# A change to a kernel

A Trainium2 kernel in raw Bass. Each change is traced through the code before it is run; then its result is given, and at the end why.

## The inputs

The reference program's inputs, by name, type and shape:

~~~text
x: float32 [4, 32, 128, 128]
L0_conv_norm1_w: float32 [1]
L0_conv_norm1_b: float32 [1]
L0_conv_Kcw: float32 [1, 32, 32, 17, 2]
L0_conv_Ksw: float32 [32, 1]
L0_conv_Qcw: float32 [1, 32, 32, 17, 2]
L0_conv_Qsw: float32 [32, 1]
L0_conv_Vcw: float32 [1, 32, 32, 17, 2]
L0_conv_Vsw: float32 [32, 1]
L0_conv_Pcw: float32 [32, 1, 64, 33, 2]
L0_conv_Psw: float32 [1, 32]
L0_conv_attn_w: float32 [1]
L0_conv_attn_b: float32 [1]
L0_conv_norm2_w: float32 [1]
L0_conv_norm2_b: float32 [1]
L0_conv_m0cw: float32 [1, 1, 64, 33, 2]
L0_conv_m0sw: float32 [1, 1]
L0_conv_m1cw: float32 [1, 1, 64, 33, 2]
L0_conv_m1sw: float32 [1, 1]
L0_conv_mon_w: float32 [1]
L0_conv_mon_b: float32 [1]
L1_attn_Wq: float32 [128, 128]
L1_attn_Wk: float32 [128, 128]
L1_attn_Wv: float32 [128, 128]
L1_ffn_gate_w: float32 [64, 128]
L1_ffn_gate_b: float32 [64]
L1_ffn_weight1: float32 [64, 129, 512]
L1_ffn_weight2: float32 [64, 513, 128]
~~~

## The kernel

This version passes the check below. Parts that the changes do not touch are left out, as marked.

~~~python
import numpy as np
import concourse.bass as bass
from concourse import mybir
from contextlib import ExitStack
F32 = mybir.dt.float32
ALU = mybir.AluOpType
ACT = mybir.ActivationFunctionType
AX = mybir.AxisListType
B, T, H, W = 4, 32, 128, 128
N = B * T
NH = 32
KY, KX = 64, 33
M = KY * KX
LK, LX = 32, 17
ML = LK * LX
NLC = -(-ML // 128)
NR = 6
MR = M // NR
NQ = 8
GW, GE = 4, 16384
EPS = 1e-5
TOK = H * T
NT = T
D = W
EX, HID, TOPK = 64, 512, 8
EG = 4
NEG = -1e30
SCALE = float(D) ** -0.5
CONST_LAYOUT = [("ident", 128), ("ones", 128), ("group", 128), ("mask", 128), ("fh", 66), ("fwr", 132), ("fwi", 132),
# ... lines 30 to 53 left out
    def __init__(self, eng, sem):
        self.eng, self.sem, self.base, self.n = eng, sem, 0, 0
    def later(self, ins):
        self.n += 1
        ins.then_inc(self.sem, 1)
        self.eng.wait_ge(self.sem, self.base + self.n)
def conv_attn_hybrid(nc, io, out):
    with ExitStack() as ctx:
        def sb(name, shape):
            return ctx.enter_context(nc.sbuf_tensor(name, shape, F32))
        sems = {}
        def sem(name):
            if name not in sems:
                sems[name] = ctx.enter_context(nc.semaphore(name))
            return sems[name]
        CW = sum(w for _, w in CONST_LAYOUT)
        U = sb("U", [128, N, W])
        V = sb("V", [128, 128 * 128])
        A = sb("A", [128, N, 2 * KX])
        Z = sb("Z", [128, 3, M])
        DB = sb("DB", [128, 3, 512])
        CST = sb("CST", [128, CW])
        ST = sb("ST", [128, N, 6])
        MI = sb("MI", [128, 2128])
        PS = ctx.enter_context(nc.psum_tensor("PS", [128, 8, 512], F32))
        e_dram = nc.dram_tensor("e_planes", (NR, NH, 3, MR), F32, kind="Internal").ap()
        x_dram = nc.dram_tensor("x_planes", (NR, N, 3, MR), F32, kind="Internal").ap()
        m_dram = nc.dram_tensor("masks", (B, EX, TOK), F32, kind="Internal").ap()
# ... lines 82 to 85 left out
        ident, ones = cst["ident"], cst["ones"]
        Uf = U[:].rearrange("p n w -> p (n w)")
        Af = A[:].rearrange("p n k -> p (n k)")
        Vn = V[:].rearrange("p (n w) -> p n w", w=W)
        Zk = Z[:].rearrange("p c (k x) -> p c k x", x=KX)
        at = [0]
        def mi(width):
            at[0] += width
            assert at[0] <= 2128
            return MI[:, at[0] - width:at[0]]
        CT = mi(3 * NLC * NH).rearrange("p (c k n) -> p c k n", c=3, k=NLC)
# ... lines 97 to 99 left out
        PAR = {n: par[:, i:i + 1] for i, n in enumerate(
# ... lines 101 to 110 left out
        lay = mi(8)
        WS = mi(8 * 128).rearrange("p (k n) -> p k n", k=8)
        XN = Uf[:, 0:3072].rearrange("p (c i w) -> p c i w", c=3, i=8)
        XQ = Uf[:, 3072:5120].rearrange("p (c i w) -> p c i w", c=2, i=8)
        XE = Uf[:, 0:2 * M].rearrange("p (c m) -> p c m", c=2)
        XEk = Uf[:, 0:2 * M].rearrange("p (c k x) -> p c k x", c=2, x=KX)
        XL = Uf[:, 4224:5312].rearrange("p (c m) -> p c m", c=2)
        XET = Uf[:, 5376:9600].rearrange("p (k n) -> p k n", n=N)
        XLT = Uf[:, 9600:10880].rearrange("p (c k n) -> p c k n", c=2, k=NLC)
        ZP = [Uf[:, o:o + 2048].rearrange("p (n s) -> p n s", n=16) for o in (0, 2048, 5376, 7424)]
        SD = Uf[:, 12928:13952].rearrange("p (n s) -> p n s", n=NH)
        SE = Uf[:, 13952:14976].rearrange("p (n s) -> p n s", n=NH)
        PT = Uf[:, 8448:9472].rearrange("p (g s) -> p g s", g=NQ)
        EB = Uf[:, 9600:12768].rearrange("p (c k m) -> p c k m", c=3, k=3)
        YB = Uf[:, 0:8448].rearrange("p (c b k m) -> p c b k m", c=2, b=B, k=3)
        XR = Af.rearrange("p (c b k m) -> p c b k m", c=2, b=B, k=3)
        SG = Uf[:, 10880:12928].rearrange("p (k n) -> p k n", n=128)
        SG2 = SG[:, 0, :]
        MV = WS[:, 0:2, :].rearrange("p k n -> p (k n)")
        root_args = [rc[:, 0:4], istat[:, 2:3], WS[:, 3, :], WS[:, 5, :], lay[:, 2:3], lay[:, 2:3], WS[:, 3, :]]
        XS = Af[:, 0:M]
        WP = V[0:NH, 0:2 * M].rearrange("p (k x c) -> p k x c", k=KY, c=2)
        QKV = V[0:NH, 4224:7488].rearrange("p (w k x c) -> p w k x c", w=3, k=LK, c=2)
        P3 = V[0:NH, 7488:13824].rearrange("p (k m) -> p k m", k=3)
        CR = V[0:NH, 13824:14368]
        CI = V[0:NH, 14368:14912]
# ... lines 137 to 141 left out
        QT = V[:, 0:TOK]
        KT = V[:, TOK:2 * TOK]
        VV = V[:, 2 * TOK:3 * TOK].rearrange("p (t d) -> p t d", d=D)
        XT = V[:, 3 * TOK:4 * TOK]
        AF = [Af, Z[:].rearrange("p c m -> p (c m)")]
        SR = [Af[:, 0:TOK], Af[:, TOK:2 * TOK]]
        XO = AF[1][:, 0:TOK].rearrange("p (t d) -> p t d", d=D)
        WT3 = AF[1][:, 4096:4096 + 384].rearrange("p (c h) -> p c h", c=3)
        WN3 = AF[1][:, 4480:4864].rearrange("p (c h) -> p c h", c=3)
        PTB = DB
        bmax = AF[1][:, 4864:4880]
        mraw, nmax, rsum, rden = (AF[1][:, 4880 + 2 * i:4882 + 2 * i] for i in range(4))
        gmx = AF[1][:, 4888:4892]
        tkr = AF[1][:, 4896:5024]
        tkn = AF[1][:, 5024:5152]
# ... lines 157 to 163 left out
        NF2, NTR, NIM = 11, 17, 32
        CH = NT * (NT // 4 + 1) // 2
        blocks = [i // 4 + 1 for i in range(NT)]
        first = [sum(blocks[:i]) for i in range(NT)]
        XL2 = V[:, 0:2 * TOK].rearrange("p (t d) -> p t d", d=D)
        XT2 = V[:, 2 * TOK:4 * TOK]
        MN = V[:, 2 * TOK:3 * TOK].rearrange("p (t e) -> p t e", e=2 * EX)
        LG, LR = Af[:, 0:TOK], Af[:, TOK:2 * TOK]
# ... lines 172 to 174 left out
        HB = WS[:, 2, :].rearrange("p (c x) -> p c x", c=2)
        HG = WS[:, 3, :].rearrange("p (c x) -> p c x", c=2)
        OT = WS[:, 4:6, :].rearrange("p k n -> p (k n)").rearrange("p (b e) -> p b e", b=B)
        GZ = WS[:, 6:8, :]
        MTB = Af[0:EX, 0:2 * TOK].rearrange("p (c t) -> p c t", c=2)
        NG = EX // EG
        def sync_l1(sp):
            for b2 in range(2):
                sp.dma_start(gb2[EX * b2:EX * b2 + EX], io["L1_ffn_gate_b"].unsqueeze(1)).then_inc(sem("l1w_in"), 16)
            sp.wait_ge(sem("l1_start"), 1)
            sp.dma_start(B1T, io["L1_ffn_weight1"][:, D, :].rearrange("e (p k) -> p e k", k=4)).then_inc(sem("b1_in"), 16)
# ... lines 186 to 205 left out
        def store(sp, b):
            for h in range(2):
                sp.wait_ge(sem("fin_ready"), 8 * b + 4 * h + 4)
                i = T * b + 16 * h
                sp.dma_start(out_nat[:, i:i + 16, :], U[:, i:i + 16, :]).then_inc(sem("out_done"), 16)
        def tensor_l1(pe):
            pe.wait_ge(sem("l1w_in"), 16 * 7)
            pe.wait_ge(sem("x1_ready"), 16)
            for i in range(3):
                pe.transpose(PS[:, 0, 128 * i:128 * i + 128], WN3[:, i, :], ident)
            pe.transpose(PS[:, 0, 384:384 + EX], gwn, ident[0:EX, 0:EX]).then_inc(sem("wt_mm"), 1)
            pe.wait_ge(sem("wt_ready"), 1)
            with pe.Fori(0, B) as b:
                pe.wait_ge(sem("tokens_ready"), b + 1)
                for g in range(32):
                    if g >= 4:
                        pe.wait_ge(sem(f"pre_ev{g % 2}"), b * 16 + (g - 4) // 2 + 1)
                    if g == 8:
# ... lines 224 to 226 left out
                    k = g % 8
                    if g < 8:
                        for j in range(4):
                            mm = pe.transpose(o[:, 128 * j:128 * j + 128], XO[:, 4 * k + j, :], ident)
                    elif g < 24:
                        mm = pe.matmul(o, WT3[:, g // 8 - 1, :], XT[:, 512 * k:512 * k + 512], start=True, stop=True)
                    else:
                        for j in range(4):
                            mm = pe.matmul(o[:, 128 * j:128 * j + 128], XT[:, 512 * k + 128 * j:512 * k + 128 * j + 128],
                                           WT3[:, 2, :], start=True, stop=True)
                    mm.then_inc(sem("pre_mm"), 1)
                pe.wait_ge(sem("pre_ev0"), b * 16 + 16)
                pe.wait_ge(sem("pre_ev1"), b * 16 + 16)
                def scores(i):
                    for j in range(blocks[i]):
                        c = first[i] + j
                        w = min(512, 128 * (i + 1) - 512 * j)
                        if c >= 3:
                            pe.wait_ge(sem("sc_ev"), b * CH + c - 2)
                        last = j == blocks[i] - 1
                        mm = pe.matmul(PS[:, c % 3, 0:w], QT[:, 128 * i:128 * i + 128], KT[:, 512 * j:512 * j + w], start=True, stop=not last)
                        if last:
                            mm = pe.matmul(PS[:, c % 3, w - 128:w], ident, cst["mask"], start=False, stop=True)
                        mm.then_inc(sem("sc_mm"), 1)
                def turn(i, j):
                    c = first[i] + j
                    if c >= 3:
                        pe.wait_ge(sem(f"t_ev{(c - 3) % 2}"), b * (CH // 2) + (c - 3) // 2 + 1)
                    for k in range(4 * j, min(4 * j + 4, i + 1)):
                        mm = pe.transpose(PS[:, 3 + c % 3, 128 * (k % 4):128 * (k % 4) + 128], SR[i % 2][:, 128 * k:128 * k + 128], ident)
                    mm.then_inc(sem("t_mm"), 1)
                def weigh(i, j):
                    c = first[i] + j
                    pe.wait_ge(sem(f"t_ev{c % 2}"), b * (CH // 2) + c // 2 + 1)
                    if j == 0 and i >= 2:
                        pe.wait_ge(sem("o_ev"), b * NT + i - 1)
                    for k in range(4 * j, min(4 * j + 4, i + 1)):
                        mm = pe.matmul(PS[:, 6 + i % 2, 0:128], PTB[:, c % 3, 128 * (k % 4):128 * (k % 4) + 128], VV[:, k, :],
                                       start=(k == 0), stop=(k == i))
                    mm.then_inc(sem("w_mm"), 1)
                scores(0)
                for i in range(NT):
                    if i + 1 < NT:
                        scores(i + 1)
                    pe.wait_ge(sem("exp_ready"), b * NT + i + 1)
                    turn(i, 0)
                    for j in range(blocks[i]):
# ... lines 274 to 308 left out
            def hidden(g):
                pe.wait_ge(sem(f"ew_in{g % 4}"), 32 * (g // 4 + 1))
                if g >= 2:
                    pe.wait_ge(sem("h_ev"), g - 1)
                for e in range(EG):
                    for k in range(4):
                        mm = pe.matmul(PS[:, g % 2, 16 * e + 4 * k:16 * e + 4 * k + 4], W1B[:, g % 4, e, k:HID:4],
                                       poolT[:, :, EG * g + e], start=True, stop=True)
                mm.then_inc(sem("e1_mm"), 1)
            def result(g):
                pe.wait_ge(sem("hg_ready"), g + 1)
                if g >= 2:
                    pe.wait_ge(sem("ot_ev"), g - 1)
                for e in range(EG):
                    for k in range(4):
                        mm = pe.matmul(PS[:, 2 + g % 2, 4 * e:4 * e + 4], W2B[:, g % 4, e, k, :], HG[:, g % 2, 16 * e + 4 * k:16 * e + 4 * k + 4],
                                       start=(k == 0), stop=(k == 3))
                mm.then_inc(sem("e2_mm"), 1)
# ... lines 327 to 343 left out
                    mm = pe.matmul(PS[:, g % 4, 128 * j:128 * j + 128], MTB[:, b % 2, 512 * (g % 8) + 128 * j:512 * (g % 8) + 128 * j + 128],
                                   outE[:, b, :], start=True, stop=True)
                mm.then_inc(sem("fin_mm"), 1)
        def scalar_l1(act):
            def root8():
                act.wait_ge(sem("var_ready"), 8 + root8.n)
                act.activation(WS[:, 3, :], WS[:, 3, :], ACT.Sqrt).then_inc(sem("root_ready"), 1)
                root8.n += 1
            root8.n = 0
            root8()
            with act.Fori(0, B) as b:
                for g in range(1, 32, 2):
                    k = g % 8
                    act.wait_ge(sem("pre_mm"), b * 32 + g + 1)
                    dst = (XT, QT, KT, V[:, 2 * TOK:3 * TOK])[g // 8][:, 512 * k:512 * k + 512]
                    act.activation(dst, PS[:, g % 4, :], ACT.Copy).then_inc(sem("pre_ev1"), 1)
                for i in range(NT):
                    act.wait_ge(sem("nm_ready"), b * NT + i + 1)
                    s = SR[i % 2][:, 0:128 * (i + 1)]
                    act.activation(s, s, ACT.Exp, scale=SCALE, bias=nmax[:, i % 2:i % 2 + 1],
                                   accum_out=rsum[:, i % 2:i % 2 + 1]).then_inc(sem("exp_ready"), 1)
                    for c in range(first[i], first[i] + blocks[i]):
                        if c % 2:
                            w = min(512, 128 * (i + 1) - 512 * (c - first[i]))
                            act.wait_ge(sem("t_mm"), b * CH + c + 1)
                            if c >= 3:
                                act.wait_ge(sem("w_mm"), b * CH + c - 2)
                            act.activation(PTB[:, c % 3, 0:w], PS[:, 3 + c % 3, 0:w], ACT.Copy).then_inc(sem("t_ev1"), 1)
            root8()
            for q in range(2):
                for g in range(1, 16, 2):
                    act.wait_ge(sem("g_mm"), 24 * q + g + 1)
                    act.activation(XT2[:, 512 * g:512 * g + 512], PS[:, g % 4, :], ACT.Copy).then_inc(sem("g_ev1"), 1)
                act.wait_ge(sem("gm_ready"), q + 1)
                act.activation(LG, LG, ACT.Exp, bias=gmx[:, 0:1], accum_out=gmx[:, 1:2]).then_inc(sem("gexp_ready"), 1)
                for g in range(1, 8, 2):
                    act.wait_ge(sem("g_mm"), 24 * q + 16 + g + 1)
                    act.activation(V[:, 2 * TOK + 512 * g:2 * TOK + 512 * g + 512], PS[:, g % 4, :], ACT.Copy).then_inc(sem("g_ev1"), 1)
            for g in range(NG):
                act.wait_ge(sem("h_ev"), g + 1)
                if g >= 2:
                    act.wait_ge(sem("e2_mm"), g - 1)
                act.activation(HG[:, g % 2, :], HB[:, g % 2, :], ACT.Gelu).then_inc(sem("hg_ready"), 1)
        def vector_l1(dve, st, image_stats, row_moments):
            later = st.later
            def token_norm(ready):
                row_moments()
                m, e, v = WS[:, 0, :], WS[:, 1, :], WS[:, 3, :]
                later(dve.tensor_tensor(v, m, m, ALU.mult))
                later(dve.tensor_tensor(v, e, v, ALU.subtract))
                dve.tensor_scalar(v, v, EPS, None, ALU.add).then_inc(sem("var_ready"), 1)
                dve.wait_ge(sem("root_ready"), ready)
                later(dve.reciprocal(tkr, v))
                later(dve.scalar_tensor_tensor(tkn, m, -1.0, tkr, ALU.mult, ALU.mult))
            for k in range(NIM):
                if k % 2 == 0:
                    dve.wait_ge(sem("x1_ready"), k // 2 + 1)
                ins = image_stats(U, k)
            later(ins)
            token_norm(8)
            dve.wait_ge(sem("wt_mm"), 1)
            dve.tensor_copy(WT3.rearrange("p c h -> p (c h)"), PS[:, 0, 0:384])
            later(dve.memset(GZ, 0.0))
            dve.tensor_copy(GZ[:, 0, 0:EX], PS[:, 0, 384:384 + EX])
            dve.tensor_copy(GZ[:, 1, EX:2 * EX], PS[:, 0, 384:384 + EX]).then_inc(sem("wt_ready"), 1)
            tick = lay[:, 0:1]
            later(dve.memset(tick, 0.0))
            dve.memset(tick, 0.0).then_inc(sem("l1_start"), 1)
            base = st.n
            with dve.Fori(0, B) as b:
                tiles = bass.ts(b, NT)
                dve.tensor_tensor(XO, U[:, tiles, :], tkr[:, tiles].unsqueeze(2).broadcast_to([128, NT, D]), ALU.mult).then_inc(sem("tokens_scaled"), 1)
                dve.wait_ge(sem("tokens_scaled"), b + 1)
                dve.memset(tick, 0.0)
                dve.tensor_tensor(XO, XO, tkn[:, tiles].unsqueeze(2).broadcast_to([128, NT, D]), ALU.add).then_inc(sem("tokens_ready"), 1)
                for g in range(0, 32, 2):
                    k = g % 8
                    dve.wait_ge(sem("pre_mm"), b * 32 + g + 1)
                    dst = (XT, QT, KT, V[:, 2 * TOK:3 * TOK])[g // 8][:, 512 * k:512 * k + 512]
                    dve.tensor_copy(dst, PS[:, g % 4, :]).then_inc(sem("pre_ev0"), 1)
                def take_scores(i):
                    for j in range(blocks[i]):
                        c = first[i] + j
                        w = min(512, 128 * (i + 1) - 512 * j)
                        dve.wait_ge(sem("sc_mm"), b * CH + c + 1)
                        if i >= 2 and j == 0:
                            dve.wait_ge(sem("t_mm"), b * CH + first[i - 1])
                        dve.tensor_scalar(SR[i % 2][:, 512 * j:512 * j + w], PS[:, c % 3, 0:w], 1.0, -3e38, ALU.mult, ALU.max,
                                          accum_out=bmax[:, 8 * (i % 2) + j:8 * (i % 2) + j + 1]).then_inc(sem("sc_ev"), 1)
                    dve.wait_ge(sem("sc_ev"), b * CH + first[i] + blocks[i])
                    dve.tensor_reduce(mraw[:, i % 2:i % 2 + 1], bmax[:, 8 * (i % 2):8 * (i % 2) + blocks[i]], AX.X, ALU.max).then_inc(sem("mr_ready"), 1)
                    dve.wait_ge(sem("mr_ready"), b * NT + i + 1)
                    dve.tensor_scalar(nmax[:, i % 2:i % 2 + 1], mraw[:, i % 2:i % 2 + 1], -SCALE, None, ALU.mult).then_inc(sem("nm_ready"), 1)
                def finish(i):
                    dve.reciprocal(rden[:, i % 2:i % 2 + 1], rsum[:, i % 2:i % 2 + 1]).then_inc(sem("rd_ready"), 1)
                    dve.wait_ge(sem("rd_ready"), b * NT + i + 1)
                    dve.wait_ge(sem("w_mm"), b * CH + first[i] + blocks[i])
                    dve.tensor_scalar(XO[:, i, :], PS[:, 6 + i % 2, 0:128], rden[:, i % 2:i % 2 + 1], None, ALU.mult).then_inc(sem("o_ev"), 1)
                take_scores(0)
                for i in range(NT):
                    if i + 1 < NT:
                        take_scores(i + 1)
                    dve.wait_ge(sem("exp_ready"), b * NT + i + 1)
                    for c in range(first[i], first[i] + blocks[i]):
                        if c % 2 == 0:
                            w = min(512, 128 * (i + 1) - 512 * (c - first[i]))
                            dve.wait_ge(sem("t_mm"), b * CH + c + 1)
                            if c >= 3:
                                dve.wait_ge(sem("w_mm"), b * CH + c - 2)
                            dve.tensor_copy(PTB[:, c % 3, 0:w], PS[:, 3 + c % 3, 0:w]).then_inc(sem("t_ev0"), 1)
                    finish(i)
                dve.wait_ge(sem("o_ev"), b * NT + NT)
                dve.memset(tick, 0.0)
                dve.tensor_tensor(U[:, tiles, :], U[:, tiles, :], XO, ALU.add).then_inc(sem("t2_ready"), 1)
                dve.wait_ge(sem("t2_ready"), b + 1)
                dve.memset(tick, 0.0)
            for k in range(NIM):
                ins = image_stats(U, k)
            later(ins)
            token_norm(9)
            for q in range(2):
                tiles = slice(2 * NT * q, 2 * NT * q + 2 * NT)
                later(dve.tensor_tensor(XL2, U[:, tiles, :], tkr[:, tiles].unsqueeze(2).broadcast_to([128, 2 * NT, D]), ALU.mult))
                dve.tensor_tensor(XL2, XL2, tkn[:, tiles].unsqueeze(2).broadcast_to([128, 2 * NT, D]), ALU.add).then_inc(sem("xl2_ready"), 1)
                for g in range(0, 16, 2):
                    dve.wait_ge(sem("g_mm"), 24 * q + g + 1)
# ... lines 470 to 472 left out
                for g in range(8):
                    dve.wait_ge(sem("lg_mm"), 8 * q + g + 1)
                    dve.tensor_scalar(LG[:, 512 * g:512 * g + 512], PS[:, 4 + g % 2, :], gb2, -3e38, ALU.add, ALU.max,
                                      accum_out=bmax[:, g:g + 1]).then_inc(sem("lg_ev"), 1)
                dve.wait_ge(sem("lg_ev"), 8 * q + 8)
                later(dve.tensor_reduce(gmx[:, 0:1], bmax[:, 0:8], AX.X, ALU.max))
# ... lines 479 to 485 left out
                for g in range(0, 8, 2):
                    dve.wait_ge(sem("g_mm"), 24 * q + 16 + g + 1)
                    dve.tensor_copy(V[:, 2 * TOK + 512 * g:2 * TOK + 512 * g + 512], PS[:, g % 4, :]).then_inc(sem("g_ev0"), 1)
                dve.wait_ge(sem("pool_mm"), q + 1)
                dve.tensor_copy(poolT[:, 2 * q:2 * q + 2, :].rearrange("p b e -> p (b e)"), PS[:, 6, 128 * q:128 * q + 128]).then_inc(sem("pool_ev"), 1)
            dve.wait_ge(sem("b1_in"), 16)
            def take_result(g):
                dve.wait_ge(sem("e2_mm"), g + 1)
                dve.tensor_copy(OT[:, :, EG * g:EG * g + EG], PS[:, 2 + g % 2, 0:16].rearrange("p (e b) -> p b e", b=B)).then_inc(sem("ot_ev"), 1)
# ... lines 495 to 511 left out
        def value_products(eng, k, bs, done):
            r = k // NQ
            nb = bs.stop - bs.start
            eng.wait_ge(sem(f"e_in{k % 3}"), 16 * (k // 3 + 1))
            if k % NQ == 0:
                eng.wait_ge(sem(f"xr_modes{r % 2}"), 64 * (r // 2 + 1))
            if k >= 2:
                eng.wait_ge(sem("v_mm"), k - 1)
            eng.tensor_tensor(YB[:, k % 2, bs].rearrange("p b k m -> p b (k m)"), XR[:, r % 2, bs].rearrange("p b k m -> p b (k m)"),
                              EB[:, k % 3].rearrange("p k m -> p (k m)").unsqueeze(1).broadcast_to([128, nb, 3 * MR]),
                              ALU.mult).then_inc(sem(done), 1)
        def score_products(eng, z):
            h, k = z // (4 * NLC), z // 4 % NLC
            xc, wc = ((0, 0), (1, 1), (1, 0), (0, 2))[z % 4]
            w = min(128, ML - 128 * k)
            if z >= 4:
                eng.wait_ge(sem("s_mm"), z - 3)
            eng.tensor_tensor(ZP[z % 4][0:w], XLT[0:w, xc, k, :].unsqueeze(1).broadcast_to([w, 16, N]),
                              CT[0:w, wc, k, 16 * h:16 * h + 16].unsqueeze(2).broadcast_to([w, 16, N]),
                              ALU.mult).then_inc(sem("zp_pool" if z % 4 == 3 else "zp_dve"), 1)
        def emptied(eng, what, g, rounds=0, groups=0):
            eng.wait_ge(sem(f"{what}{g % 2}"), rounds * ((groups + 1 - g % 2) // 2) + g // 2 + 1)
        def all_emptied(eng, what, rounds, groups):
            eng.wait_ge(sem(f"{what}0"), rounds * ((groups + 1) // 2))
            eng.wait_ge(sem(f"{what}1"), rounds * (groups // 2))
        def forward_evacs(eng, layer, mmsem, scale):
            odd = eng.engine == nc.scalar.engine
            for g in range(int(odd), NF2, 2):
                eng.wait_ge(sem(mmsem), max(layer - 1, 0) * NF2 + g + 1)
                n = 3 if g < NF2 - 1 else 2
                j0 = 1 if g == 0 else 0
# ... lines 543 to 554 left out
        def _(sp):
# ... lines 556 to 567 left out
            for i, n in enumerate(PAR):
                src = io[f"L0_conv_{n}"]
                src = src if n.startswith("m") and n.endswith("sw") else src.unsqueeze(0)
                sp.dma_start(PAR[n], src.broadcast_to([128, 1])).then_inc(sem("w_in"), 16)
            for c in range(3, 16):
                sp.wait_ge(sem("f1_mm"), 2 * (c - 2))
# ... lines 574 to 588 left out
            def load_modes(r):
                if r >= 2:
                    sp.wait_ge(sem("y_dve"), NQ * (r - 1))
                    sp.wait_ge(sem("y_pool"), NQ * (r - 1))
                for n in range(4):
                    sp.dma_start(XR[32 * n:32 * n + 32, r % 2].rearrange("p b k m -> p b (k m)"), x_dram[r].rearrange("(b s) k m -> s b (k m)", b=B)
                                 ).then_inc(sem(f"xr_modes{r % 2}"), 16)
# ... lines 596 to 608 left out
            for i, n in enumerate(("m0cw", "m1cw")):
                sp.wait_ge(sem("f2_mm_m"), NF2 * (i + 1))
                sp.dma_start(Af[:, 0:2 * M], io[f"L0_conv_{n}"].rearrange("a b k x c -> (a b) (k x c)")
                             .broadcast_to([128, 2 * M])).then_inc(sem("mw_in"), 16)
            sp.wait_ge(sem("tr_mm"), 3 * NTR)
            for k in range(16):
                if k >= 3:
                    sp.wait_ge(sem("x1_ready"), k - 2)
                sp.dma_start(AF[1][:, 1024 * (k % 3):1024 * (k % 3 + 1)].rearrange("p (i w) -> p i w", w=W),
                             x_nat[:, 8 * k:8 * k + 8, :]).then_inc(sem(f"xr_in{k % 3}"), 16)
            sp.wait_ge(sem("x1_ready"), 16)
            for i, n in enumerate("qkv"):
                sp.dma_start(WN3[:, i, :], io[f"L1_attn_W{n}"]).then_inc(sem("l1w_in"), 16)
# ... lines 622 to 624 left out
        @block.gpsimd
        def _(pool):
            pool.wait_ge(sem("rim_ready"), 1)
            rb = rim.unsqueeze(1).broadcast_to([128, 32, 128])
            cb = cim.unsqueeze(1).broadcast_to([128, 32, 128])
            for i in range(4):
                v = V[:, 4096 * i:4096 * (i + 1)].rearrange("p (h w) -> p h w", w=W)
                pool.wait_ge(sem(f"xi_in{i}"), 16)
                pool.tensor_tensor(v, v, rb, ALU.mult).then_inc(sem("xg_scaled"), 1)
                pool.wait_ge(sem("xg_scaled"), i + 1)
                pool.tensor_tensor(v, v, cb, ALU.add).then_inc(sem("xg_ready"), 1)
            pool.wait_ge(sem("xlt_ev"), 1)
            pool.wait_ge(sem("ct_ready"), 1)
            pool.wait_ge(sem("gram_mm"), 1)
            for z in range(3, 8 * NLC, 4):
                score_products(pool, z)
            for k in range(NR * NQ):
                value_products(pool, k, slice(B - 1, B), "y_pool")
            for k in range(16):
                pool.wait_ge(sem(f"xr_in{k % 3}"), 16 * (k // 3 + 1))
                pool.wait_ge(sem("o_ready"), 8 * (k + 1))
                u = U[:, 8 * k:8 * k + 8, :]
                pool.tensor_tensor(u, u, AF[1][:, 1024 * (k % 3):1024 * (k % 3 + 1)].rearrange("p (i w) -> p i w", w=W),
                                   ALU.add).then_inc(sem("x1_ready"), 1)
        @block.tensor
        def _(pe):
            pe.wait_ge(sem("consts_in"), 16)
            def half_forward(layer, k, src, bank_evac):
                if k >= 4:
                    pe.wait_ge(sem(bank_evac), k - 3 + 32 * layer)
                for j in range(4):
                    mm = pe.matmul(PS[:, k % 4, 66 * j:66 * j + 66], src(j), cst["fh"], start=True, stop=True)
                mm.then_inc(sem("f1_mm"), 1)
            def forward(layer, mmsem):
                pe.wait_ge(sem("a_ready"), layer + 1)
                for g in range(NF2):
                    if g >= 4:
                        emptied(pe, "f2_ev", g - 4, layer, NF2)
                    for j in range(3):
                        ky = 3 * g + j
                        o = PS[:, g % 4, 132 * j:132 * j + 132]
                        pe.matmul(o, A[:, :, ky], cst["fwr"], start=True, stop=False)
                        mm = pe.matmul(o, A[:, :, KX + ky], cst["fwi"], start=False, stop=True)
                    mm.then_inc(sem(mmsem), 1)
# ... lines 669 to 679 left out
                def rows(k):
                    if k >= 2:
                        pe.wait_ge(sem("i1_ev"), 32 * layer + k - 1)
                    for j in range(4):
                        mm = pe.matmul(PS[0:66, 4 + k % 2, 128 * j:128 * j + 128], A_modes[:, :, 4 * k + j], cst["ih"],
                                       start=True, stop=True)
                    mm.then_inc(sem("i1_mm"), 1)
                def columns(k):
                    pe.wait_ge(sem("i1_ev"), 32 * layer + k + 1)
                    if k >= 2:
                        pe.wait_ge(sem("i2_ev"), 32 * layer + k - 1)
                    for j in range(4):
                        mm = pe.matmul(PS[:, 6 + k % 2, 128 * j:128 * j + 128], DB[0:66, k % 3, 128 * j:128 * j + 128],
                                       cst["iw"][0:66, :], start=True, stop=True)
                    mm.then_inc(sem("i2_mm"), 1)
# ... lines 695 to 719 left out
            pe.transpose(PS[:, 7, 0:128], SG[:, 6, :], ident)
            pe.transpose(PS[:, 7, 128:256], SG[:, 7, :], ident).then_inc(sem("is_mm"), 1)
            forward(0, "f2_mm_x")
            pe.wait_ge(sem("xe_ready"), 1)
# ... lines 724 to 801 left out
            def root():
                root.n += 1
                act.wait_ge(sem("var_ready"), root.n)
                v = root_args[root.n - 1]
                act.activation(v, v, ACT.Sqrt).then_inc(sem("root_ready"), 1)
# ... lines 807 to 849 left out
            def gelu(k):
                act.wait_ge(sem("y1_ready"), k + 1)
                v = Vn[:, 4 * k:4 * k + 4, :]
                act.activation(v, v, ACT.Gelu).then_inc(sem("src_ready"), 1)
# ... lines 854 to 868 left out
                act.activation(U[:, i, :], U[:, i, :], ACT.Identity, scale=WS[:, 4, i:i + 1], bias=WS[:, 6, i:i + 1]).then_inc(sem("ua_ready"), 1)
            scalar_l1(act)
        @block.vector
        def _(dve):
# ... lines 873 to 922 left out
            def half_evac(layer, k):
                dve.wait_ge(sem("f1_mm"), 32 * layer + k + 1)
                dve.tensor_copy(A[:, 4 * k:4 * k + 4, :].rearrange("p n k -> p (n k)"), PS[:, k % 4, 0:264]).then_inc(sem("f1_ev"), 1)
# ... lines 926 to 1035 left out
            def value_sums(r):
                m = slice(MR * r, MR * r + MR)
                dve.wait_ge(sem("k1_ready"), r + 1)
                if r == 0:
                    dve.wait_ge(sem("x_out"), 48)
                dve.tensor_tensor(Z[:, 0, m], Z[:, 2, m], PS[:, 3 * (r % 2) + 2, 0:MR], ALU.subtract)
                later(dve.tensor_tensor(Z[:, 1, m], Z[:, 2, m], PS[:, 3 * (r % 2) + 1, 0:MR], ALU.add))
                dve.tensor_scalar(Z[:, 2, m], Z[:, 0, m], -1.0, None, ALU.mult).then_inc(sem("zv_ev"), 1)
# ... lines 1044 to 1056 left out
            def transposed_evacs(layer):
                for g in range(0, NTR, 2):
                    dve.wait_ge(sem("tr_mm"), layer * NTR + g + 1)
                    w = 512 if g < NTR - 1 else 256
                    dve.tensor_copy(Af[:, 512 * g:512 * g + w], PS[:, g % 4, 0:w]).then_inc(sem("tr_ev0"), 1)
            def image_stats(src, k):
                for j in range(4):
                    ins = dve.bn_stats(ST[:, 4 * k + j, :], src[:, 4 * k + j, :])
                return ins
            def row_moments():
                s = ST[:].rearrange("p n k -> p k n")
                t, m, e = WS[:, 2, :], WS[:, 0, :], WS[:, 1, :]
                later(dve.tensor_tensor(m, s[:, 1], s[:, 4], ALU.add))
                later(dve.tensor_scalar(m, m, 0.5, None, ALU.mult))
                later(dve.tensor_tensor(e, s[:, 2], s[:, 5], ALU.add))
                later(dve.tensor_scalar(e, e, 1.0 / 128, None, ALU.mult))
                for i in (1, 4):
                    later(dve.scalar_tensor_tensor(t, s[:, i], 0.5, s[:, i], ALU.mult, ALU.mult))
                    later(dve.tensor_tensor(e, e, t, ALU.add))
# ... lines 1076 to 1109 left out
            for k in range(NIM):
                for i in range(4 * k, 4 * k + 4):
                    ins = dve.tensor_scalar(Vn[:, i, :], U[:, i, :], WS[:, 6, i:i + 1], WS[:, 7, i:i + 1], ALU.mult, ALU.add)
                ins.then_inc(sem("src_ready"), 1)
                if k >= 2:
                    half_evac(1, k - 2)
            half_evac(1, NIM - 2)
            half_evac(1, NIM - 1)
            for layer in (1, 2):
# ... lines 1119 to 1121 left out
                dve.wait_ge(sem("f1_ev"), 32 * (layer + 1))
                dve.memset(lay[:, 4:5], 0.0).then_inc(sem("a_ready"), 1)
                forward_evacs(dve, layer, "f2_mm_m", 1.0)
                dve.wait_ge(sem("mw_in"), 16 * layer)
# ... lines 1126 to 1144 left out
                later(dve.tensor_reduce(lay[:, 3:4], DB[:, 0, 0:128], AX.X, ALU.add))
                dve.memset(lay[:, 4:5], 0.0).then_inc(sem("yr_ready"), 1)
                dve.memset(lay[:, 5:6], 0.0).then_inc(sem("yi_ready"), 1)
                dve.wait_ge(sem("vsum"), 2 * layer)
                later(dve.tensor_tensor(lay[:, 2:3], lay[:, 0:1], lay[:, 1:2], ALU.add))
                later(dve.tensor_scalar(lay[:, 2:3], lay[:, 2:3], 2.0, EPS, ALU.mult, ALU.add))
                dve.scalar_tensor_tensor(lay[:, 2:3], lay[:, 3:4], -1.5, lay[:, 2:3], ALU.mult, ALU.add).then_inc(sem("var_ready"), 1)
                dve.wait_ge(sem("root_ready"), 4 + layer)
                later(dve.reciprocal(lay[:, 6:7], lay[:, 2:3]))
# ... lines 1154 to 1158 left out
                for k in range(NIM):
                    dve.wait_ge(sem("i2_mm"), NIM * layer + k + 1)
                    v4 = Vn[:, 4 * k:4 * k + 4, :]
                    y = dve.scalar_tensor_tensor(v4, v4, sw, PS[:, 6 + k % 2, :].rearrange("p (n w) -> p n w", w=W), ALU.mult, ALU.add)
                    y.then_inc(sem("i2_ev"), 1)
                    if layer == 1:
                        dve.wait_ge(sem("i2_ev"), NIM * layer + k + 1)
                        dve.memset(lay[:, 7:8], 0.0).then_inc(sem("y1_ready"), 1)
                    elif k >= 1:
                        dve.wait_ge(sem("i2_ev"), NIM * layer + k)
                        image_stats(Vn, k - 1)
            dve.wait_ge(sem("i2_ev"), 3 * NIM)
            later(image_stats(Vn, NIM - 1))
            row_moments()
            dve.memset(lay[:, 0:1], 0.0).then_inc(sem("mv_ready"), 1)
            dve.wait_ge(sem("mv_mm"), 2)
            later(dve.tensor_copy(mu, PS[:, 0, 0:128]))
# ... lines 1176 to 1181 left out
            later(dve.tensor_tensor(b2, mu, v, ALU.mult))
            later(dve.tensor_scalar(b2, b2, -1.0, PAR["mon_b"], ALU.mult, ALU.add))
            dve.tensor_tensor(r2, v2, b2, ALU.add).then_inc(sem("fin_coef"), 1)
            for i in range(N):
                dve.wait_ge(sem("ua_ready"), i + 1)
                dve.scalar_tensor_tensor(U[:, i, :], Vn[:, i, :], WS[:, 3, i:i + 1], U[:, i, :], ALU.mult, ALU.add).then_inc(sem("o_ready"), 1)
            vector_l1(dve, st, image_stats, row_moments)
_INS = ['x', 'L0_conv_norm1_w', 'L0_conv_norm1_b', 'L0_conv_Kcw', 'L0_conv_Ksw', 'L0_conv_Qcw', 'L0_conv_Qsw', 'L0_conv_Vcw',
        'L0_conv_Vsw', 'L0_conv_Pcw', 'L0_conv_Psw', 'L0_conv_attn_w', 'L0_conv_attn_b', 'L0_conv_norm2_w', 'L0_conv_norm2_b',
        'L0_conv_m0cw', 'L0_conv_m0sw', 'L0_conv_m1cw', 'L0_conv_m1sw', 'L0_conv_mon_w', 'L0_conv_mon_b', 'L1_attn_Wq',
        'L1_attn_Wk', 'L1_attn_Wv', 'L1_ffn_gate_w', 'L1_ffn_gate_b', 'L1_ffn_weight1', 'L1_ffn_weight2']
def kernel(**inputs):
# ... lines 1194 to 1198 left out
    for name in _INS:
        a = _np.ascontiguousarray(inputs[name])
        arrays[f"in_{name}"] = a
        io[name] = nc.dram_tensor(f"in_{name}", a.shape, mybir.dt.from_np(a.dtype), kind="ExternalInput").ap()
    c = shape_constants()
    arrays["in_consts"] = c
    io["consts"] = nc.dram_tensor("in_consts", c.shape, F32, kind="ExternalInput").ap()
    out = nc.dram_tensor("out_0", (B, T, H, W), F32, kind="ExternalOutput").ap()
# ... lines 1207 to 1210 left out
~~~

## The check

Each version is built for the chip and then run in the instruction-level simulator with its race detector on. The run must end, and the outputs must be finite and agree with the reference within bounds. A version can fail by a data race, a semaphore race, a deadlock, NaN or inf, wrong values, a read of memory that it has not written, or a refusal by the build. The simulator fills memory that was never written with NaN and refuses most reads of bytes that still belong to an earlier tile. The race detector takes semaphore waits and drains, with what follows from them, as order. Queue order serves between TensorE's matmuls and transposes, except in the row-tile case below; on another engine it does not order a compute instruction's write after an earlier compute instruction's read, whatever the distance. It also counts as data races, when nothing orders them, two engines on one PSUM bank and 32-partition quadrant, reads included; two matmuls from different row tiles of one tiling mode into one bank and quadrant; and two Pool instructions in which different Q7 cores both read or both write the same 16 partitions, the cores being counted from each operand's start partition. A wait on an engine's compute instruction covers its earlier compute instructions. Most reads of SBUF or PSUM bytes last written under another tensor's name are refused, padding included.

## Change 1, to the kernel above

~~~diff
--- before.py
+++ after.py
@@ -144,8 +144,8 @@
         VV = V[:, 2 * TOK:3 * TOK].rearrange("p (t d) -> p t d", d=D)
         XT = V[:, 3 * TOK:4 * TOK]
         AF = [Af, Z[:].rearrange("p c m -> p (c m)")]
-        SR = [Af[:, 0:TOK], Af[:, TOK:2 * TOK]]
-        XO = AF[1][:, 0:TOK].rearrange("p (t d) -> p t d", d=D)
+        SR = [Af[:, 0:TOK], Af[:, TOK:2 * TOK], XT]
+        XB = AF[1][:, 0:TOK].rearrange("p (t d) -> p t d", d=D)
         WT3 = AF[1][:, 4096:4096 + 384].rearrange("p (c h) -> p c h", c=3)
         WN3 = AF[1][:, 4480:4864].rearrange("p (c h) -> p c h", c=3)
         PTB = DB
@@ -217,6 +217,7 @@
             pe.wait_ge(sem("wt_ready"), 1)
             with pe.Fori(0, B) as b:
                 pe.wait_ge(sem("tokens_ready"), b + 1)
+                pe.wait_ge(sem("batch_begun"), b + 1)
                 for g in range(32):
                     if g >= 4:
                         pe.wait_ge(sem(f"pre_ev{g % 2}"), b * 16 + (g - 4) // 2 + 1)
@@ -227,7 +228,7 @@
                     k = g % 8
                     if g < 8:
                         for j in range(4):
-                            mm = pe.transpose(o[:, 128 * j:128 * j + 128], XO[:, 4 * k + j, :], ident)
+                            mm = pe.transpose(o[:, 128 * j:128 * j + 128], XB[:, 4 * k + j, :], ident)
                     elif g < 24:
                         mm = pe.matmul(o, WT3[:, g // 8 - 1, :], XT[:, 512 * k:512 * k + 512], start=True, stop=True)
                     else:
@@ -253,7 +254,7 @@
                     if c >= 3:
                         pe.wait_ge(sem(f"t_ev{(c - 3) % 2}"), b * (CH // 2) + (c - 3) // 2 + 1)
                     for k in range(4 * j, min(4 * j + 4, i + 1)):
-                        mm = pe.transpose(PS[:, 3 + c % 3, 128 * (k % 4):128 * (k % 4) + 128], SR[i % 2][:, 128 * k:128 * k + 128], ident)
+                        mm = pe.transpose(PS[:, 3 + c % 3, 128 * (k % 4):128 * (k % 4) + 128], SR[i % 3][:, 128 * k:128 * k + 128], ident)
                     mm.then_inc(sem("t_mm"), 1)
                 def weigh(i, j):
                     c = first[i] + j
@@ -265,9 +266,10 @@
                                        start=(k == 0), stop=(k == i))
                     mm.then_inc(sem("w_mm"), 1)
                 scores(0)
+                scores(1)
                 for i in range(NT):
-                    if i + 1 < NT:
-                        scores(i + 1)
+                    if i + 2 < NT:
+                        scores(i + 2)
                     pe.wait_ge(sem("exp_ready"), b * NT + i + 1)
                     turn(i, 0)
                     for j in range(blocks[i]):
@@ -344,6 +346,15 @@
                     mm = pe.matmul(PS[:, g % 4, 128 * j:128 * j + 128], MTB[:, b % 2, 512 * (g % 8) + 128 * j:512 * (g % 8) + 128 * j + 128],
                                    outE[:, b, :], start=True, stop=True)
                 mm.then_inc(sem("fin_mm"), 1)
+        def pool_l1(pool):
+            pool.wait_ge(sem("norm_ready"), 1)
+            for b in range(B):
+                tiles = slice(NT * b, NT * b + NT)
+                if b >= 1:
+                    pool.wait_ge(sem("pre_mm"), 32 * b - 24)
+                pool.tensor_tensor(XB, U[:, tiles, :], tkr[:, tiles].unsqueeze(2).broadcast_to([128, NT, D]), ALU.mult).then_inc(sem("tokens_scaled"), 1)
+                pool.wait_ge(sem("tokens_scaled"), b + 1)
+                pool.tensor_tensor(XB, XB, tkn[:, tiles].unsqueeze(2).broadcast_to([128, NT, D]), ALU.add).then_inc(sem("tokens_ready"), 1)
         def scalar_l1(act):
             def root8():
                 act.wait_ge(sem("var_ready"), 8 + root8.n)
@@ -359,7 +370,7 @@
                     act.activation(dst, PS[:, g % 4, :], ACT.Copy).then_inc(sem("pre_ev1"), 1)
                 for i in range(NT):
                     act.wait_ge(sem("nm_ready"), b * NT + i + 1)
-                    s = SR[i % 2][:, 0:128 * (i + 1)]
+                    s = SR[i % 3][:, 0:128 * (i + 1)]
                     act.activation(s, s, ACT.Exp, scale=SCALE, bias=nmax[:, i % 2:i % 2 + 1],
                                    accum_out=rsum[:, i % 2:i % 2 + 1]).then_inc(sem("exp_ready"), 1)
                     for c in range(first[i], first[i] + blocks[i]):
@@ -395,12 +406,8 @@
                 dve.wait_ge(sem("root_ready"), ready)
                 later(dve.reciprocal(tkr, v))
                 later(dve.scalar_tensor_tensor(tkn, m, -1.0, tkr, ALU.mult, ALU.mult))
-            for k in range(NIM):
-                if k % 2 == 0:
-                    dve.wait_ge(sem("x1_ready"), k // 2 + 1)
-                ins = image_stats(U, k)
-            later(ins)
             token_norm(8)
+            dve.memset(lay[:, 0:1], 0.0).then_inc(sem("norm_ready"), 1)
             dve.wait_ge(sem("wt_mm"), 1)
             dve.tensor_copy(WT3.rearrange("p c h -> p (c h)"), PS[:, 0, 0:384])
             later(dve.memset(GZ, 0.0))
@@ -411,11 +418,7 @@
             dve.memset(tick, 0.0).then_inc(sem("l1_start"), 1)
             base = st.n
             with dve.Fori(0, B) as b:
-                tiles = bass.ts(b, NT)
-                dve.tensor_tensor(XO, U[:, tiles, :], tkr[:, tiles].unsqueeze(2).broadcast_to([128, NT, D]), ALU.mult).then_inc(sem("tokens_scaled"), 1)
-                dve.wait_ge(sem("tokens_scaled"), b + 1)
-                dve.memset(tick, 0.0)
-                dve.tensor_tensor(XO, XO, tkn[:, tiles].unsqueeze(2).broadcast_to([128, NT, D]), ALU.add).then_inc(sem("tokens_ready"), 1)
+                dve.memset(lay[:, 1:2], 0.0).then_inc(sem("batch_begun"), 1)
                 for g in range(0, 32, 2):
                     k = g % 8
                     dve.wait_ge(sem("pre_mm"), b * 32 + g + 1)
@@ -426,9 +429,9 @@
                         c = first[i] + j
                         w = min(512, 128 * (i + 1) - 512 * j)
                         dve.wait_ge(sem("sc_mm"), b * CH + c + 1)
-                        if i >= 2 and j == 0:
-                            dve.wait_ge(sem("t_mm"), b * CH + first[i - 1])
-                        dve.tensor_scalar(SR[i % 2][:, 512 * j:512 * j + w], PS[:, c % 3, 0:w], 1.0, -3e38, ALU.mult, ALU.max,
+                        if i >= 3 and j == 0:
+                            dve.wait_ge(sem("t_mm"), b * CH + first[i - 2])
+                        dve.tensor_scalar(SR[i % 3][:, 512 * j:512 * j + w], PS[:, c % 3, 0:w], 1.0, -3e38, ALU.mult, ALU.max,
                                           accum_out=bmax[:, 8 * (i % 2) + j:8 * (i % 2) + j + 1]).then_inc(sem("sc_ev"), 1)
                     dve.wait_ge(sem("sc_ev"), b * CH + first[i] + blocks[i])
                     dve.tensor_reduce(mraw[:, i % 2:i % 2 + 1], bmax[:, 8 * (i % 2):8 * (i % 2) + blocks[i]], AX.X, ALU.max).then_inc(sem("mr_ready"), 1)
@@ -438,11 +441,18 @@
                     dve.reciprocal(rden[:, i % 2:i % 2 + 1], rsum[:, i % 2:i % 2 + 1]).then_inc(sem("rd_ready"), 1)
                     dve.wait_ge(sem("rd_ready"), b * NT + i + 1)
                     dve.wait_ge(sem("w_mm"), b * CH + first[i] + blocks[i])
-                    dve.tensor_scalar(XO[:, i, :], PS[:, 6 + i % 2, 0:128], rden[:, i % 2:i % 2 + 1], None, ALU.mult).then_inc(sem("o_ev"), 1)
+                    if i > 0:
+                        dve.wait_ge(sem("o_ev"), b * NT + i)
+                    dve.memset(tick, 0.0)
+                    u = U[:, bass.ds(b * NT + i, 1), :]
+                    dve.scalar_tensor_tensor(u, PS[:, 6 + i % 2, 0:128].unsqueeze(1), rden[:, i % 2:i % 2 + 1], u, ALU.mult, ALU.add).then_inc(sem("o_ev"), 1)
+                    if i > 0:
+                        dve.bn_stats(ST[:, bass.ds(b * NT + i - 1, 1), :], U[:, bass.ds(b * NT + i - 1, 1), :])
                 take_scores(0)
+                take_scores(1)
                 for i in range(NT):
-                    if i + 1 < NT:
-                        take_scores(i + 1)
+                    if i + 2 < NT:
+                        take_scores(i + 2)
                     dve.wait_ge(sem("exp_ready"), b * NT + i + 1)
                     for c in range(first[i], first[i] + blocks[i]):
                         if c % 2 == 0:
@@ -454,12 +464,8 @@
                     finish(i)
                 dve.wait_ge(sem("o_ev"), b * NT + NT)
                 dve.memset(tick, 0.0)
-                dve.tensor_tensor(U[:, tiles, :], U[:, tiles, :], XO, ALU.add).then_inc(sem("t2_ready"), 1)
-                dve.wait_ge(sem("t2_ready"), b + 1)
-                dve.memset(tick, 0.0)
-            for k in range(NIM):
-                ins = image_stats(U, k)
-            later(ins)
+                dve.bn_stats(ST[:, bass.ds(b * NT + NT - 1, 1), :], U[:, bass.ds(b * NT + NT - 1, 1), :]).then_inc(sem("stats_done"), 1)
+            dve.wait_ge(sem("stats_done"), B)
             token_norm(9)
             for q in range(2):
                 tiles = slice(2 * NT * q, 2 * NT * q + 2 * NT)
@@ -646,6 +652,7 @@
                 u = U[:, 8 * k:8 * k + 8, :]
                 pool.tensor_tensor(u, u, AF[1][:, 1024 * (k % 3):1024 * (k % 3 + 1)].rearrange("p (i w) -> p i w", w=W),
                                    ALU.add).then_inc(sem("x1_ready"), 1)
+            pool_l1(pool)
         @block.tensor
         def _(pe):
             pe.wait_ge(sem("consts_in"), 16)
@@ -1182,9 +1189,15 @@
             later(dve.tensor_tensor(b2, mu, v, ALU.mult))
             later(dve.tensor_scalar(b2, b2, -1.0, PAR["mon_b"], ALU.mult, ALU.add))
             dve.tensor_tensor(r2, v2, b2, ALU.add).then_inc(sem("fin_coef"), 1)
-            for i in range(N):
-                dve.wait_ge(sem("ua_ready"), i + 1)
-                dve.scalar_tensor_tensor(U[:, i, :], Vn[:, i, :], WS[:, 3, i:i + 1], U[:, i, :], ALU.mult, ALU.add).then_inc(sem("o_ready"), 1)
+            for i in range(N + 24):
+                if i < N:
+                    dve.wait_ge(sem("ua_ready"), i + 1)
+                    dve.scalar_tensor_tensor(U[:, i, :], Vn[:, i, :], WS[:, 3, i:i + 1], U[:, i, :], ALU.mult, ALU.add).then_inc(sem("o_ready"), 1)
+                if i >= 24 and i % 4 == 3:
+                    k = (i - 24) // 4
+                    dve.wait_ge(sem("x1_ready"), k // 2 + 1)
+                    ins = image_stats(U, k)
+            later(ins)
             vector_l1(dve, st, image_stats, row_moments)
 _INS = ['x', 'L0_conv_norm1_w', 'L0_conv_norm1_b', 'L0_conv_Kcw', 'L0_conv_Ksw', 'L0_conv_Qcw', 'L0_conv_Qsw', 'L0_conv_Vcw',
         'L0_conv_Vsw', 'L0_conv_Pcw', 'L0_conv_Psw', 'L0_conv_attn_w', 'L0_conv_attn_b', 'L0_conv_norm2_w', 'L0_conv_norm2_b',
~~~

### Trace

1. The diff, hunk by hunk.
 - SR gains a third slot, SR[2] = XT = V[:, 12288:16384]. XO becomes XB, on the same bytes AF[1][:, 0:4096].
 - PE waits on the new `batch_begun`, transposes XB, turns from SR[i % 3], and runs `scores` two rows ahead.
 - New `pool_l1`: Pool builds XB from U, tkr and tkn. Semaphores are norm_ready, pre_mm, tokens_scaled and tokens_ready.
 - ACT: Exp works in SR[i % 3]; nmax and rsum keep `i % 2`.
 - DVE: the first statistics loop leaves `vector_l1`; norm_ready and batch_begun are added; token scaling is removed.
 - DVE `take_scores`: SR[i % 3], with the t_mm wait moved to `first[i - 2]` for i >= 3; bmax, mraw and nmax keep `i % 2`.
 - DVE `finish` adds straight into U and runs bn_stats on tile i-1. `take_scores` runs two rows ahead. stats_done replaces the second statistics loop.
 - `pool_l1(pool)` is called, and the first statistics are merged into the o_ready loop of N + 24 trips.

2. Merged statistics loop. Does `dve.wait_ge(sem("x1_ready"), k // 2 + 1)` ask for something not yet issued? At i=27, k=0 and x1_ready 1 needs o_ready 8, while 28 are issued. At i=87, k=15 and x1_ready 8 needs o_ready 64, while 88 are issued. At i=151, k=31 and x1_ready 16 needs o_ready 128, all issued at i=127. No cycle arises. The last `ins` is the bn_stats of i=151, and `later(ins)` covers all earlier DVE work before `row_moments` reads ST.

3. Pool tokens, b=0. XB covers AF[1] columns 0 to 4095, whose first 3072 Pool itself read in its x1 adds. Is that read ordered before the write? DVE waited for x1_ready 16, then ran `token_norm(8)`, then raised norm_ready, on which Pool waits, so those reads are finished. tkr and tkn are written under `later`, so they have landed. WN3, WT3, bmax and tkr all start at column 4096 or above, clear of XB. Both operands are SBUF, legal for Pool, and every operand starts at partition 0, so the Q7 cores keep their own partitions.

4. Pool tokens, b=1. `pool.wait_ge(sem("pre_mm"), 32 * b - 24)` is 8, reached when transpose group g=7 of batch 0 completes; XB has no printed reader after it. b=3 waits for 72 = 64 + 8. Pool then reads U tiles 32 to 63, which DVE alters next in batch 1's `finish`. That follows w_mm, hence PE's `tokens_ready` wait of 2, hence Pool's add and its earlier multiply. The second norm rewrites tkr after batch 3, behind the same chain with value 4. This part holds.

5. XT as SR[2]. The first write is in `take_scores(2)`, after sc_mm 3; the PE increment follows the projection matmuls that read XT, and MATMULs complete in program order. Its last use in a batch is row 29. Batch 1's copies into XT wait for `pre_mm` 33 or 34, which PE reaches after the turns of row 29. The bytes are properly handed over in both directions.

6. SR reuse. Row 3 goes to SR[0] and waits for t_mm >= first[1] = 1, row 0's turn. Row 31 goes to SR[1] and waits for first[29], so every turn of row 28 is complete. The ring of three score slots matches the lookahead of two.

7. Score banks and progress. blocks = 1 for rows 0 to 3, so c = 0, 1, 2, 3. `scores(2)` has c=2 and no sc_ev wait; `scores(3)` waits for sc_ev 1, given by `take_scores(0)`. In a middle trip, i=10, DVE takes row 12 after the turns of row 9, which PE issued in its previous trip. Lines 274 on hold part of PE's turn and weigh order and are left out; the printed waits show no cycle.

8. The one-column buffers did not grow with the lookahead. Is nmax[:, 0:1] still safe? DVE before its first `exp_ready` wait now runs `take_scores(0)`, `take_scores(1)`, then at i=0 `take_scores(2)`. The first writes nmax column 0 and raises nm_ready to 1. ACT may then start Exp(0) with `bias=nmax[:, i % 2:i % 2 + 1]`, reading column 0. `take_scores(2)` writes column 0 again through `dve.tensor_scalar(nmax[:, i % 2:i % 2 + 1], ...)`.

9. What stands between that read and that write? In `take_scores(2)` the waits are sc_mm 3, sc_ev 3 and mr_ready 3. The t_mm wait is guarded by `i >= 3` and is absent. sc_mm 3 comes from PE `scores(2)`, issued before PE's `exp_ready` 1 wait. sc_ev and mr_ready are DVE's own. None passes through Exp(0). The DVE wait `exp_ready, b * NT + i + 1` follows the overwrite. In the old order `take_scores(2)` ran in trip i=1, after trip 0's wait for exp_ready 1, and that wait had protected the column.

10. Does a later row regain the order? Row 12 waits for t_mm of row 9, and DVE has waited for exp_ready 10, which covers Exp(9). Exp(10) reads nmax column 0 and row 12 overwrites it, so the gap recurs. Row 31 overwrites column 1 with only Exp(28) covered, while Exp(29) is the reader.

11. rsum has the mirror fault. Exp(2) writes rsum column 0 after nm_ready 3, which `take_scores(2)` raises before `finish(0)` runs `dve.reciprocal(rden[...], rsum[...])`. ACT's wait for t_mm 2 in row 1 leads back at most to t_ev0 of DVE's trip 0, before the reciprocal. A second unordered pair follows. bmax and mraw are safe: only DVE touches them, and its sc_ev and mr_ready waits separate each reduction from the reuse.

12. `finish` and its neighbours. For i > 0 the wait `o_ev, b * NT + i` precedes the bn_stats on tile i-1, so its input has landed. The PSUM operand is the single bank 6 + i % 2, with U as the SBUF operand, legal on VectorE. PE reuses that bank after `o_ev`. tick is rewritten only after rd_ready or o_ev. stats_done reaches 4 before `token_norm(9)`. `batch_begun` keeps PE behind DVE's previous batch. The `XO` name does not remain in printed lines; left-out lines cannot be checked.

13. Weighing. The Pool tokens, XT slot, merged statistics and U update are ordered. The column pairs nmax and rsum are still two deep under a lookahead of two rows. The missing order at row 2 of batch 0 exists on every schedule, so the race detector should report the DVE write of nmax column 0 against Exp(0)'s read, or the rsum pair. Wrong maxima or sums could follow, but the race would be met first. The forecast is a data race in SBUF.

Verdict before the run: it fails with a data race (chance of passing: 4 in 100).

### Result

The version failed with a data race.

~~~text
RaceCondition: Single-core race (core 0)
WRITE(Z) without proper synchronization with prior op READ(Z) which is Activation instruction #420, but this WRITE is only synchronized with Activation instructions through #419.
Prior Instruction I-8393 : ACT Activation wait:S[nm_ready]>=R[Activation_tmp_8390] out=[dt.float32@A_set:[[8448, 128], [1, 128]], dt.float32@Z_set+4884:[[6336, 128], [1, 1]]] in=[dt.float32@A_set:[[8448, 128], [1, 128]], dt.float32@Z_set+4882:[[6336, 128], [1, 1]], 0.08838834764831845, 0] func=ActivationFunctionType.Exp  update:S[exp_ready]++1
Current Instruction I-11434 : DVE TensorScalarPtr wait:S[mr_ready]>=R[DVE_tmp_11347] out=[dt.float32@Z_set+4882:[[6336, 128], [1, 1]]] in=[dt.float32@Z_set+4880:[[6336, 128], [1, 1]], -0.08838834764831845] op0=AluOpType.mult reverse0=False op1=AluOpType.bypass reverse1=False apply_transpose=False is_tensor_scalar_addr=False is_scalar_tensor_tensor=False is_tensor_tensor_scan=False negate_second_output=False  update:S[nm_ready]++1
~~~

## Trying a fix

Steps 8 and 9 found this. The prior Activation is row 0's Exp, with bias at Z+4882, `nmax` column 0; the current DVE write to Z+4882 is row 2's. Its Activation cover stops at #419 and the Exp is #420. Step 11's `rsum` pair needs the same cure.

~~~diff
--- before.py
+++ after.py
@@ -151,5 +151,7 @@
         PTB = DB
         bmax = AF[1][:, 4864:4880]
-        mraw, nmax, rsum, rden = (AF[1][:, 4880 + 2 * i:4882 + 2 * i] for i in range(4))
+        mraw = AF[1][:, 4880:4882]
+        nmax, rsum = AF[1][:, 4882:4885], AF[1][:, 4885:4888]
+        rden = rsum
         gmx = AF[1][:, 4888:4892]
         tkr = AF[1][:, 4896:5024]
@@ -372,6 +374,6 @@
                     act.wait_ge(sem("nm_ready"), b * NT + i + 1)
                     s = SR[i % 3][:, 0:128 * (i + 1)]
-                    act.activation(s, s, ACT.Exp, scale=SCALE, bias=nmax[:, i % 2:i % 2 + 1],
-                                   accum_out=rsum[:, i % 2:i % 2 + 1]).then_inc(sem("exp_ready"), 1)
+                    act.activation(s, s, ACT.Exp, scale=SCALE, bias=nmax[:, i % 3:i % 3 + 1],
+                                   accum_out=rsum[:, i % 3:i % 3 + 1]).then_inc(sem("exp_ready"), 1)
                     for c in range(first[i], first[i] + blocks[i]):
                         if c % 2:
@@ -437,7 +439,7 @@
                     dve.tensor_reduce(mraw[:, i % 2:i % 2 + 1], bmax[:, 8 * (i % 2):8 * (i % 2) + blocks[i]], AX.X, ALU.max).then_inc(sem("mr_ready"), 1)
                     dve.wait_ge(sem("mr_ready"), b * NT + i + 1)
-                    dve.tensor_scalar(nmax[:, i % 2:i % 2 + 1], mraw[:, i % 2:i % 2 + 1], -SCALE, None, ALU.mult).then_inc(sem("nm_ready"), 1)
+                    dve.tensor_scalar(nmax[:, i % 3:i % 3 + 1], mraw[:, i % 2:i % 2 + 1], -SCALE, None, ALU.mult).then_inc(sem("nm_ready"), 1)
                 def finish(i):
-                    dve.reciprocal(rden[:, i % 2:i % 2 + 1], rsum[:, i % 2:i % 2 + 1]).then_inc(sem("rd_ready"), 1)
+                    dve.reciprocal(rden[:, i % 3:i % 3 + 1], rsum[:, i % 3:i % 3 + 1]).then_inc(sem("rd_ready"), 1)
                     dve.wait_ge(sem("rd_ready"), b * NT + i + 1)
                     dve.wait_ge(sem("w_mm"), b * CH + first[i] + blocks[i])
@@ -446,5 +448,5 @@
                     dve.memset(tick, 0.0)
                     u = U[:, bass.ds(b * NT + i, 1), :]
-                    dve.scalar_tensor_tensor(u, PS[:, 6 + i % 2, 0:128].unsqueeze(1), rden[:, i % 2:i % 2 + 1], u, ALU.mult, ALU.add).then_inc(sem("o_ev"), 1)
+                    dve.scalar_tensor_tensor(u, PS[:, 6 + i % 2, 0:128].unsqueeze(1), rden[:, i % 3:i % 3 + 1], u, ALU.mult, ALU.add).then_inc(sem("o_ev"), 1)
                     if i > 0:
                         dve.bn_stats(ST[:, bass.ds(b * NT + i - 1, 1), :], U[:, bass.ds(b * NT + i - 1, 1), :])
~~~

Row i+3 rewrites `nmax` after DVE's wait for Exp(i), and Exp(i+3) follows `finish(i)` through `nm_ready`. The reciprocal in place keeps `mraw` 2, `nmax` 3 and `rsum` 3 within columns 4880 to 4887, clear of `gmx`. No wait is added, so no new cycle. The remaining risks are a left-out use of these names and a second fault behind the first; a pass is likely. Chance of passing: 86 in 100.

The patched version passed the check.

The pass confirms that the race is gone and that no second fault stood behind it in the check. The patched version was not run on a chip. The patch cures the fault and adds no wait; it gives up only the separate `rden` columns, since the reciprocal overwrites the sum. The `rsum` hunks were not run alone. A DVE wait on `exp_ready` for row i-2 before the `nmax` write of row i would also order that pair, with `rsum` still to mend (not run).

## Why change 1 failed

The deciding rule is that a write must be ordered after another engine's earlier read. It comes from the message and from the check. The Trainium skill's architecture page calls unsynchronised access by independent engines a real hazard. Before the change, `take_scores(2)` ran in trip 1, after trip 0's wait for exp_ready 1. On a chip, Exp(0) could take row 2's `nmax` value as its bias if ACT lags (not run).

The trace in hindsight. The forecast was right. Step 9 decided it, by finding that none of the waits before row 2's write "passes through Exp(0)". Recounted, the column arithmetic in step 10 holds: row 12 against Exp(10), and row 31 against Exp(29).

Step 11's second fault is in the code but not in the message. The patched version lacks it: Exp(3) is the next to write `rsum` column 0, and it needs nm_ready 4, which DVE raises after `finish(0)`. The same order covers the reciprocal in place.

Step 7 said that part of PE's turn and weigh order is left out. Step 12 said the same of possible uses of `XO`. The patched version's pass supports both closings.

To carry over. When a change deepens a software pipeline by a row, list every per-row buffer, small `[P, 1]` statistics included. Check that each reuse is ordered after the slot's last reader, by a wait or by a chain of waits. A further slot helps where the existing waits then reach that reader, as they do here.
